# A change to a kernel

A Trainium2 kernel in Tile for eight cores. Each change is traced through the code before it is run; then its result is given, and at the end why.

## The inputs

From the reference program:

~~~python
kernel_name = 'mk_prb_d1_jaxref_r2_11a9bf'
_drawn_inputs = setup_float32
def setup_float32(seed: int=0):
    np.random.seed(seed)
    _w = jnp.asarray
    def _L0_attn_setup():
        import jax, jax.numpy as jnp
        import numpy as np
        B, S, E = (2, 1024, 512)
        H, W_SIZE = (16, 128)
        D = E // H
        key = jax.random.key(0)
        ks = jax.random.split(key, 7)
        std = 1.0 / np.sqrt(E)
        return {'x': jax.random.normal(ks[0], (B, S, E), dtype=jnp.float32), 'Wq': jax.random.normal(ks[1], (E, E), dtype=jnp.float32) * std, 'bq': jax.random.normal(ks[2], (E,), dtype=jnp.float32) * std, 'Wk': jax.random.normal(ks[3], (E, E), dtype=jnp.float32) * std, 'bk': jax.random.normal(ks[4], (E,), dtype=jnp.float32) * std, 'Wv': jax.random.normal(ks[5], (E, E), dtype=jnp.float32) * std, 'bv': jax.random.normal(ks[6], (E,), dtype=jnp.float32) * std}
    _L0_attn_in = _L0_attn_setup()
    def _L0_ffn_setup():
        import math
        import jax, jax.numpy as jnp
        import numpy as np
        CAPACITY_FACTOR = 1.25
        key = jax.random.key(0)
        ks = jax.random.split(key, 5)
        B, S, H, F, E = (4, 2048, 512, 512, 32)
        scale_in = 1.0 / math.sqrt(H)
        scale_mid = 1.0 / math.sqrt(F)
        return {'x': jax.random.normal(ks[0], (B, S, H), dtype=jnp.float32), 'w_router': jax.random.normal(ks[1], (H, E), dtype=jnp.float32) * scale_in, 'w_gate': jax.random.normal(ks[2], (E, H, F), dtype=jnp.float32) * scale_in, 'w_up': jax.random.normal(ks[3], (E, H, F), dtype=jnp.float32) * scale_in, 'w_down': jax.random.normal(ks[4], (E, F, H), dtype=jnp.float32) * scale_mid}
    _L0_ffn_in = _L0_ffn_setup()
    _d = {'L0_attn_x': _L0_attn_in['x'], 'L0_attn_Wq': _L0_attn_in['Wq'], 'L0_attn_bq': _L0_attn_in['bq'], 'L0_attn_Wk': _L0_attn_in['Wk'], 'L0_attn_bk': _L0_attn_in['bk'], 'L0_attn_Wv': _L0_attn_in['Wv'], 'L0_attn_bv': _L0_attn_in['bv'], 'L0_ffn_w_router': _L0_ffn_in['w_router'], 'L0_ffn_w_gate': _L0_ffn_in['w_gate'], 'L0_ffn_w_up': _L0_ffn_in['w_up'], 'L0_ffn_w_down': _L0_ffn_in['w_down']}
    _x0 = _d['L0_attn_x']
    _d['L0_attn_x'] = jax.random.normal(jax.random.fold_in(jax.random.key(0), 1), (8, 1024, 512), dtype=_x0.dtype)
    del _x0
    return _d
def setup_float32(seed=0):
    import zlib
    import numpy as np
    out = dict(_drawn_inputs(seed))
    spreads = {}
    factors = {'L0_attn_Wq': 2.833, 'L0_attn_bq': 8.0, 'L0_attn_bk': 8.0, 'L0_attn_bv': 8.0}
    for name, (base, spread) in spreads.items():
        noise = np.random.default_rng([zlib.crc32(name.encode()), seed]).standard_normal(out[name].shape)
        drawn = base * np.exp(spread * noise) if base else spread * noise
        out[name] = jnp.asarray(drawn.astype(out[name].dtype))
    for name, factor in factors.items():
        out[name] = (out[name] * factor).astype(out[name].dtype)
    return out
def setup_inputs():
    return {k: jnp.asarray(v).astype(jnp.bfloat16) for k, v in setup_float32(0).items()}
~~~

## The kernel

This version passes the check below. Lines that stand in the diff are not repeated here, as marked.

~~~python
from contextlib import ExitStack
import concourse.bass as bass
import concourse.tile as tile
from concourse import mybir
from concourse.kernels.custom_comms.operand import get_peer_info
from concourse.libnrt import ArmIdentity
from concourse.masks import make_identity
BF = mybir.dt.bfloat16
F32 = mybir.dt.float32
I32 = mybir.dt.int32
U32 = mybir.dt.uint32
ALU = mybir.AluOpType
ACTF = mybir.ActivationFunctionType
AX = mybir.AxisListType
P = 128
NB = 8
E = 512
H = 16
D = 32
NE = 32
EL = 4
C = 320
CR = 321
G8 = [list(range(8))]
SCALE = float(D) ** -0.5
CORES = {}
for _k in range(128):
    _a = ArmIdentity(_k, n=128)
    CORES[_a.logical] = _a.pa
def input_shard_spec():
    shard = ("core_a", "core_b", "hbm")
    return {
        "L0_ffn_w_gate": (shard, None, None),
        "L0_ffn_w_up": (shard, None, None),
        "L0_ffn_w_down": (shard, None, None),
    }
def kernel(tc, ins, outs):
    nc = tc.nc
    x = ins["L0_attn_x"]
    out = outs[0]
    xflat = x[:, :, :].rearrange("b s e -> (b s) e")
    oflat = out[:, :, :].rearrange("b s e -> (b s) e")
    pid_sp = nc.sync.partition_id()
    pid_v = nc.vector.partition_id()
    ctx = ExitStack()
    with ctx:
        const = ctx.enter_context(tc.tile_pool(name="const", bufs=1))
        big = ctx.enter_context(tc.tile_pool(name="big", bufs=1))
        work = ctx.enter_context(tc.tile_pool(name="work", bufs=2))
        ppool = ctx.enter_context(tc.tile_pool(name="pp", bufs=4))
        spsum = ctx.enter_context(tc.tile_pool(name="sps", bufs=2, space=bass.MemoryType.PSUM))
# ... lines 52 to 68 stand in the diff
        arena = big.tile([P, 34816], BF, name="arena")
# ... lines 70 to 76 stand in the diff
        c_ref = arena[:, 21760:23040].rearrange("p (g c) -> p g c", c=64)
        eqh = arena[:, 23040:24320].rearrange("p (g c) -> p g c", c=64)
        pl = arena[:, 29696:32256].rearrange("p (k g c) -> p k g c", k=2, c=64)
        def load_experts(els):
            for el in els:
                for k, n in enumerate(("w_gate", "w_up", "w_down")):
                    nc.sync.dma_start(out=wexp[:, el, k], in_=ins["L0_ffn_" + n][el, :, :].rearrange("(t p) f -> p t f", p=P))
        load_experts((0, 1))
        ident = const.tile([P, P], BF, name="ident")
        make_identity(nc, ident[:])
        ones = const.tile([P, P], BF, name="ones")
        nc.vector.memset(ones[:], 1.0)
        warm = const.tile([P, 1], F32, name="warm")
        nc.vector.memset(warm[:], 0.0)
# ... lines 91 to 145 stand in the diff
        wc = const.tile([P, 4, NE], F32, name="wc")
        csb = const.tile([P, NE], F32, name="csb")
        nc.vector.tensor_scalar(out=csb[:], in0=csum[:], scalar1=-1.0 / E, scalar2=None, op0=ALU.mult)
        nc.vector.tensor_tensor(out=wc[:], in0=wr[:], in1=csb[:].unsqueeze(1).to_broadcast([P, 4, NE]), op=ALU.add)
        whi = const.tile([P, 4, NE], BF, name="whi")
        nc.vector.tensor_copy(whi[:], wc[:])
        wlo = const.tile([P, 4, NE], BF, name="wlo")
        nc.vector.tensor_tensor(out=wlo[:], in0=wc[:], in1=whi[:], op=ALU.subtract)
        xT = ppool.tile([P, 4, NB * P], BF, name="xT", tag="pt")
        logit = big.tile([P, NB, NE], F32, name="logit")
        mx = big.tile([P, NB], F32, name="mx")
# ... lines 157 to 185 stand in the diff
        for b in range(NB):
            nc.tensor.matmul(cn[:], lhsT=ones[:, 0:NB], rhs=oneh[:, b, :], start=(b == 0), stop=(b == NB - 1))
        pay = big.tile([NB, P + NE], F32, name="pay")
        nc.vector.tensor_copy(pay[:, 0:P], ct[:])
        nc.vector.tensor_copy(pay[:, P:P + NE], cn[:])
        rec = big.tile([NB, 8, P + NE], F32, name="rec")
        with tc.collective(replica_groups=G8, shared_outs=[rec[:]], sems=1, stream="r") as cc:
# ... lines 193 to 237 stand in the diff
        slb = big.tile([P, 64], F32, name="slb")
        nc.vector.tensor_scalar(out=slb[:], in0=cps[:], scalar1=-512.0, scalar2=slot0[:, 0:1], op0=ALU.mult, op1=ALU.add)
        totm = big.tile([64, 64, EL], BF, name="totm")
        nc.vector.tensor_tensor(out=totm[:], in0=tri[0:64, 0:64].unsqueeze(2).to_broadcast([64, 64, EL]),
                                in1=tot[:].unsqueeze(1).to_broadcast([64, 64, EL]), op=ALU.mult)
# ... lines 243 to 248 stand in the diff
        nc.vector.tensor_reduce(out=red[:], in_=posm[:], axis=AX.X, op=ALU.add)
        sli = big.tile([P, 64], I32, name="sli")
        nc.vector.tensor_tensor(out=sli[:], in0=red[:], in1=slb[:], op=ALU.add)
        loi = big.tile([P, 64], I32, name="loi")
        nc.vector.tensor_scalar(out=loi[:], in0=sli[:], scalar1=63, scalar2=None, op0=ALU.bitwise_and)
        hii = big.tile([P, 64], I32, name="hii")
        nc.vector.tensor_scalar(out=hii[:], in0=sli[:], scalar1=6, scalar2=None, op0=ALU.logical_shift_right)
        lof = big.tile([P, 64], BF, name="lof")
        nc.vector.tensor_copy(lof[:], loi[:])
        hif = big.tile([P, 64], BF, name="hif")
        nc.vector.tensor_copy(hif[:], hii[:])
        nc.vector.tensor_tensor(out=eqh, in0=hif[:].unsqueeze(1).to_broadcast([P, 20, 64]),
# ... lines 261 to 345 stand in the diff
                    nc.tensor.matmul(vs[:], lhsT=selcol[:, jb, :], rhs=v1[:, jb, hh * 8:(hh + 1) * 8, :],
                                     start=(jb == 0), stop=(jb == NB - 1))
# ... lines 348 to 369 stand in the diff
                if jb < NB - 1:
                    nc.gpsimd.affine_select(out=pt[:, hs, 2 * P:3 * P], in_=pt[:, hs, 2 * P:3 * P], pattern=[[0, 8], [-1, P]],
                                            compare_op=ALU.is_ge, fill=1.0, base=0, channel_multiplier=1)
        def pv(ib):
            for hh in range(2):
                po = mm_tile([P, 8, D + 1])
                nc.tensor.matmul(po[:], lhsT=far[:, ib, :], rhs=stk[:, hh, :], start=True, stop=False, skip_group_check=True)
                for hl in range(8):
                    h = hh * 8 + hl
                    for kb in range(max(ib - 1, 0), min(ib + 2, NB)):
                        cc0 = (ib - kb + 1) * P
                        nc.tensor.matmul(po[:, hl, :], lhsT=pts[kb][:, h, cc0:cc0 + P], rhs=v1[:, kb, h, :],
                                         start=False, stop=(hl == 7 and kb == min(ib + 1, NB - 1)), skip_group_check=True)
                ri = work.tile([P, 8, 1], F32, name="ri")
                nc.vector.reciprocal(ri[:], po[:, :, D:D + 1])
                at = work.tile([P, 8, D], F32, name="at")
# ... lines 386 to 415 stand in the diff
                pg = mm_tile([P, C])
                for kt in range(4):
                    nc.tensor.matmul(pg[:], lhsT=wexp[:, el, 0, kt, ft * P:(ft + 1) * P], rhs=xgT[:, kt, el * C:(el + 1) * C],
                                     start=(kt == 0), stop=(kt == 3))
                pu = mm_tile([P, C])
                for kt in range(4):
                    nc.tensor.matmul(pu[:], lhsT=wexp[:, el, 1, kt, ft * P:(ft + 1) * P], rhs=xgT[:, kt, el * C:(el + 1) * C],
                                     start=(kt == 0), stop=(kt == 3))
                th = work.tile([P, C], BF, name="th")
                nc.scalar.activation(out=th[:], in_=pg[:], func=ACTF.Tanh, scale=0.5)
# ... lines 426 to 469 stand in the diff
~~~

## The check

Each version is built for the chip and then run in the instruction-level simulator with its race detector on. The run must end, and the outputs must be finite and agree with the reference within bounds. A version can fail by a data race, a semaphore race, a deadlock, NaN or inf, wrong values, a read of memory that it has not written, or a refusal by the build. The simulator fills memory that was never written with NaN and refuses most reads of bytes that still belong to an earlier tile. Tile gives a tile its slot at its first write; tiles of one tag take their slots in the order in which the code first writes them, while other ready work may be reordered; a deadlock over slots is found when the kernel is built.

## Change 1, to the kernel above

~~~diff
--- before.py
+++ after.py
@@ -52,17 +52,19 @@
         mpsum = ctx.enter_context(tc.tile_pool(name="mps", bufs=4, space=bass.MemoryType.PSUM))
         def mm_tile(shape, dt=F32):
             return mpsum.tile(shape, dt, name="mm", tag="mm")
+        man = ctx.enter_context(tc.manual_schedule(engines={mybir.EngineType.PE, mybir.EngineType.Activation,
+                                                            mybir.EngineType.DVE, mybir.EngineType.Pool}))
+        wr = const.tile([P, 4, NE], BF, name="wr")
+        nc.scalar.dma_start(out=wr[:], in_=ins["L0_ffn_w_router"][:, :].rearrange("(t p) e -> p t e", p=P))
         xs = big.tile([P, NB, E], BF, name="xs")
         for i in range(4):
             nc.sync.dma_start(
                 out=xs[:, 2 * i:2 * i + 2, :],
                 in_=x[bass.ds(pid_sp, 1), i * 256:(i + 1) * 256, :].rearrange("o (n p) e -> p (o n) e", p=P),
             )
-        wr = const.tile([P, 4, NE], BF, name="wr")
-        nc.scalar.dma_start(out=wr[:], in_=ins["L0_ffn_w_router"][:, :].rearrange("(t p) e -> p t e", p=P))
         wall = ppool.tile([P, 3, 4, E], BF, name="wall", tag="pt")
         for m, n in enumerate(("Wq", "Wk", "Wv")):
-            nc.scalar.dma_start(out=wall[:, m], in_=ins["L0_attn_" + n][:, :].rearrange("(t p) k -> p t k", p=P))
+            nc.sync.dma_start(out=wall[:, m], in_=ins["L0_attn_" + n][:, :].rearrange("(t p) k -> p t k", p=P))
         braw = const.tile([16, 3, D], BF, name="braw")
         for m, n in enumerate(("bq", "bk", "bv")):
             nc.sync.dma_start(out=braw[:, m, :], in_=ins["L0_attn_" + n][:].rearrange("(c d) -> c d", d=D))
@@ -70,7 +72,7 @@
         wexp = arena[:, 0:24576].rearrange("p (e m t f) -> p e m t f", e=EL, m=3, t=4)
         xg = arena[:, 24576:29696].rearrange("p (g f) -> p g f", g=10)
         xgT = arena[:, 29696:34816].rearrange("p (t s) -> p t s", t=4)
-        recv = arena[:, 0:32768].rearrange("p (b r f) -> p b r f", b=NB, r=8)
+        recv = arena[:, 18432:34816].rearrange("p (b r f) -> p b r f", b=4, r=8)
         lo_ref = arena[:, 12288:16384].rearrange("p (l c) -> p l c", c=64)
         oh = arena[:, 16384:20480].rearrange("p (l c) -> p l c", c=64)
         hi_ref = arena[:, 20480:21760].rearrange("p (a b c) -> p a b c", b=5, c=64)
@@ -91,55 +93,28 @@
         nc.scalar.activation(out=warm[:], in_=warm[:], func=ACTF.Exp)
         desc32 = const.tile([P, NE], F32, name="desc32")
         nc.gpsimd.iota(desc32[:], pattern=[[-1, NE]], base=NE, channel_multiplier=0, allow_small_or_imprecise_dtypes=True)
+        i8 = const.tile([P, 8], F32, name="i8")
+        nc.gpsimd.iota(i8[:], pattern=[[1, 8]], base=0, channel_multiplier=0, allow_small_or_imprecise_dtypes=True)
+        mhalf = const.tile([P, NB], F32, name="mhalf")
+        nc.gpsimd.memset(mhalf[:], -0.5)
+        tri = const.tile([P, P], BF, name="tri")
+        nc.gpsimd.affine_select(out=tri[:], in_=ones[:], pattern=[[1, P]], compare_op=ALU.is_gt, fill=0.0,
+                                base=0, channel_multiplier=-1)
+        iotap = const.tile([P, 1], F32, name="iotap")
+        nc.gpsimd.iota(iotap[:], pattern=[[0, 1]], base=0, channel_multiplier=1, allow_small_or_imprecise_dtypes=True)
+        nc.gpsimd.iota(lo_ref, pattern=[[1, 64], [0, 64]], base=0, channel_multiplier=0, allow_small_or_imprecise_dtypes=True)
+        nc.gpsimd.iota(hi_ref, pattern=[[8, 4], [1, 5], [0, 64]], base=0, channel_multiplier=0, allow_small_or_imprecise_dtypes=True)
         descb = const.tile([P, NE], BF, name="descb")
         nc.vector.tensor_copy(descb[:], desc32[:])
         identf = const.tile([P, P], F32, name="identf")
         nc.vector.tensor_copy(identf[:], ident[:])
-        tri = const.tile([P, P], BF, name="tri")
-        nc.gpsimd.affine_select(out=tri[:], in_=ones[:], pattern=[[1, P]], compare_op=ALU.is_gt, fill=0.0,
-                                base=0, channel_multiplier=-1)
-        onesf = const.tile([P, P], F32, name="onesf")
-        nc.gpsimd.memset(onesf[:], 1.0)
-        mhalf = const.tile([P, NB], F32, name="mhalf")
-        nc.gpsimd.memset(mhalf[:], -0.5)
         myc = const.tile([P, EL], F32, name="myc")
         nc.vector.tensor_copy(myc[:], desc32[:, bass.ds(pid_v * EL, EL)])
         slot0 = const.tile([P, 1], F32, name="slot0")
         nc.vector.tensor_scalar(out=slot0[:], in0=myc[:, 0:1], scalar1=512.0, scalar2=None, op0=ALU.mult)
-        nc.gpsimd.iota(lo_ref, pattern=[[1, 64], [0, 64]], base=0, channel_multiplier=0, allow_small_or_imprecise_dtypes=True)
-        nc.gpsimd.iota(hi_ref, pattern=[[8, 4], [1, 5], [0, 64]], base=0, channel_multiplier=0, allow_small_or_imprecise_dtypes=True)
-        nc.gpsimd.iota(c_ref, pattern=[[0, 20], [1, 64]], base=0, channel_multiplier=0, allow_small_or_imprecise_dtypes=True)
-        iotap = const.tile([P, 1], F32, name="iotap")
-        nc.gpsimd.iota(iotap[:], pattern=[[0, 1]], base=0, channel_multiplier=1, allow_small_or_imprecise_dtypes=True)
-        i8 = const.tile([P, 8], F32, name="i8")
-        nc.gpsimd.iota(i8[:], pattern=[[1, 8]], base=0, channel_multiplier=0, allow_small_or_imprecise_dtypes=True)
         before = const.tile([P, 8], F32, name="before")
         nc.vector.tensor_copy(before[:, 0:1], i8[:, bass.ds(pid_v, 1)])
         nc.vector.tensor_scalar(out=before[:], in0=i8[:], scalar1=before[:, 0:1], scalar2=None, op0=ALU.is_lt)
-        selcol = const.tile([P, NB, 40], BF, name="selcol")
-        nc.gpsimd.memset(selcol[:], 0.0)
-        for jb in range(NB):
-            nc.gpsimd.memset(selcol[:, jb, jb:jb + 1], 1.0)
-            nc.gpsimd.memset(selcol[:, jb, 32 + jb:33 + jb], 1.0)
-        far8 = const.tile([40, 4, NB], F32, name="far8")
-        nc.gpsimd.memset(far8[:], 0.0)
-        for r0 in (0, 32):
-            nc.gpsimd.iota(far8[r0:r0 + 8, 0, :], pattern=[[1, NB]], base=0, channel_multiplier=-1, allow_small_or_imprecise_dtypes=True)
-            fr = far8[r0:r0 + 8]
-            nc.vector.tensor_tensor(out=fr[:, 1], in0=fr[:, 0], in1=fr[:, 0], op=ALU.mult)
-            nc.vector.tensor_scalar(out=fr[:, 2], in0=fr[:, 1], scalar1=1.5, scalar2=None, op0=ALU.is_ge)
-        far = const.tile([40, NB, P], BF, name="far")
-        nc.vector.tensor_copy(far[:], far8[:, 2, :].unsqueeze(2).to_broadcast([40, NB, P]))
-        def rstd(dst, var, n):
-            nc.gpsimd.tensor_scalar(out=dst, in0=var, scalar1=1e-5, scalar2=None, op0=ALU.add)
-            nc.gpsimd.tensor_tensor(out=dst, in0=dst, in1=mhalf[:, 0:n], op=ALU.pow)
-        evac_n = [0]
-        def evac(dst, src):
-            evac_n[0] += 1
-            if evac_n[0] % 2:
-                nc.vector.tensor_copy(dst, src)
-            else:
-                nc.scalar.copy(dst, src)
         csum = mm_tile([P, NE])
         for kt in range(4):
             nc.tensor.matmul(csum[:], lhsT=ones[:], rhs=wr[:, kt, :], start=(kt == 0), stop=(kt == 3))
@@ -157,29 +132,72 @@
         m2 = big.tile([P, NB], F32, name="m2")
         t0 = big.tile([P, NB, NE], BF, name="t0")
         oneh = big.tile([P, NB, NE], BF, name="oneh")
-        for hf in range(2):
-            lg = mm_tile([P, 4, NE])
-            for b in range(4):
-                blk = 4 * hf + b
-                pt = mm_tile([P, 4, P], BF)
-                for kt in range(4):
-                    nc.tensor.transpose(pt[:, kt, :], xs[:, blk, kt * P:(kt + 1) * P], ident[:])
-                xv = xT[:, :, blk * P:(blk + 1) * P]
-                if b % 2:
-                    nc.vector.tensor_copy(xv, pt[:])
-                else:
-                    nc.scalar.copy(xv, pt[:])
-                for kt in range(4):
-                    for w in (whi, wlo):
-                        nc.tensor.matmul(lg[:, b, :], lhsT=xT[:, kt, blk * P:(blk + 1) * P], rhs=w[:, kt, :],
-                                         start=(kt == 0 and w is whi), stop=(kt == 3 and w is wlo))
+        xn = big.tile([P, NB, E], BF, name="xn", tag="xn")
+        xnT = big.tile([P, 4, NB * P], BF, name="xnT")
+        st = big.tile([P, NB, 6], F32, name="st")
+        mv = big.tile([P, NB, 2], F32, name="mv")
+        rs = big.tile([P, NB], F32, name="rs")
+        lgs = {}
+        def raw_transposes(blk):
+            pt = mm_tile([P, 4, P], BF)
+            for kt in range(4):
+                nc.tensor.transpose(pt[:, kt, :], xs[:, blk, kt * P:(kt + 1) * P], ident[:])
+            nc.scalar.copy(xT[:, :, blk * P:(blk + 1) * P], pt[:])
+        def route(blk):
+            hf, b = divmod(blk, 4)
+            if b == 0:
+                lgs[hf] = spsum.tile([P, 4, NE], F32, name="lg", tag="sp")
+            for kt in range(4):
+                for w in (whi, wlo):
+                    nc.tensor.matmul(lgs[hf][:, b, :], lhsT=xT[:, kt, blk * P:(blk + 1) * P], rhs=w[:, kt, :],
+                                     start=(kt == 0 and w is whi), stop=(kt == 3 and w is wlo))
+        def choose(hf):
+            lg = lgs[hf]
             hs = slice(4 * hf, 4 * hf + 4)
             nc.vector.tensor_reduce(out=mx[:, hs], in_=lg[:], axis=AX.X, op=ALU.max)
             nc.vector.tensor_tensor(out=t0[:, hs], in0=lg[:], in1=mx[:, hs].unsqueeze(2).to_broadcast([P, 4, NE]), op=ALU.is_equal)
-            nc.scalar.copy(logit[:, hs], lg[:])
             nc.vector.tensor_tensor(out=t0[:, hs], in0=t0[:, hs], in1=descb[:].unsqueeze(1).to_broadcast([P, 4, NE]), op=ALU.mult)
             nc.vector.tensor_reduce(out=m2[:, hs], in_=t0[:, hs], axis=AX.X, op=ALU.max)
             nc.vector.tensor_tensor(out=oneh[:, hs], in0=t0[:, hs], in1=m2[:, hs].unsqueeze(2).to_broadcast([P, 4, NE]), op=ALU.is_equal)
+            nc.scalar.copy(logit[:, hs], lg[:])
+        def stats(b):
+            nc.vector.bn_stats(st[:, b, :], xs[:, b, :])
+            nc.vector.bn_aggr(mv[:, b, :], st[:, b, :])
+        def rstd(dst, var, n):
+            nc.gpsimd.tensor_scalar(out=dst, in0=var, scalar1=1e-5, scalar2=None, op0=ALU.add)
+            nc.gpsimd.tensor_tensor(out=dst, in0=dst, in1=mhalf[:, 0:n], op=ALU.pow)
+        def normalise(b):
+            nc.vector.tensor_scalar(out=xn[:, b, :], in0=xs[:, b, :], scalar1=mv[:, b, 0:1], scalar2=rs[:, b:b + 1],
+                                    op0=ALU.subtract, op1=ALU.mult)
+        def xn_transposes(b):
+            pt = mm_tile([P, 4, P], BF)
+            for kt in range(4):
+                nc.tensor.transpose(pt[:, kt, :], xn[:, b, kt * P:(kt + 1) * P], ident[:])
+            nc.scalar.copy(xnT[:, :, b * P:(b + 1) * P], pt[:])
+        wT = ppool.tile([P, 3, 4, E], BF, name="wT", tag="pt")
+        def w_transposes(m, kt):
+            pt = mm_tile([P, 4, P], BF)
+            for et in range(4):
+                nc.tensor.transpose(pt[:, et, :], wall[:, m, et, kt * P:(kt + 1) * P], ident[:])
+            nc.scalar.copy(wT[:, m, kt, :], pt[:].rearrange("p a b -> p (a b)"))
+        raw_transposes(0)
+        raw_transposes(1)
+        for i in range(1, 4):
+            raw_transposes(2 * i)
+            route(2 * i - 2)
+            raw_transposes(2 * i + 1)
+            route(2 * i - 1)
+        stats(0)
+        stats(1)
+        stats(2)
+        stats(3)
+        choose(0)
+        rstd(rs[:, 0:4], mv[:, 0:4, 1], 4)
+        stats(4)
+        stats(5)
+        route(6)
+        route(7)
+        choose(1)
         ct = mm_tile([NB, P])
         nc.tensor.transpose(ct[:], m2[:], identf[:])
         cn = mm_tile([NB, NE])
@@ -193,45 +211,23 @@
             (rs0,) = cc.sems
             cc.remote_dma_broadcast_einops(rec[:], pay[:], remote_sem=rs0, repeat="R p f -> S p R f")
             cc.wait_inc(rs0, 16, acquire=[rec[:]])
-        xn = big.tile([P, NB, E], BF, name="xn", tag="xn")
-        xnT = big.tile([P, 4, NB * P], BF, name="xnT")
-        st = big.tile([P, NB, 6], F32, name="st")
-        mv = big.tile([P, NB, 2], F32, name="mv")
-        rs = big.tile([P, NB], F32, name="rs")
-        for i in range(4):
-            for b in (2 * i, 2 * i + 1):
-                nc.vector.bn_stats(st[:, b, :], xs[:, b, :])
-                nc.vector.bn_aggr(mv[:, b, :], st[:, b, :])
-            rstd(rs[:, 2 * i:2 * i + 2], mv[:, 2 * i:2 * i + 2, 1], 2)
-            for b in (2 * i, 2 * i + 1):
-                nc.vector.tensor_scalar(out=xn[:, b, :], in0=xs[:, b, :], scalar1=mv[:, b, 0:1], scalar2=rs[:, b:b + 1],
-                                        op0=ALU.subtract, op1=ALU.mult)
-                pt = mm_tile([P, 4, P], BF)
-                for kt in range(4):
-                    nc.tensor.transpose(pt[:, kt, :], xn[:, b, kt * P:(kt + 1) * P], ident[:])
-                nc.scalar.copy(xnT[:, :, b * P:(b + 1) * P], pt[:])
-        for b in range(NB):
-            nc.gpsimd.tensor_tensor(out=xs[:, b, :], in0=xs[:, b, :], in1=xn[:, b, :], op=ALU.add)
-        wT = ppool.tile([P, 3, 4, E], BF, name="wT", tag="pt")
-        for m in range(3):
-            for kt in range(4):
-                pt = mm_tile([P, 4, P], BF)
-                for et in range(4):
-                    nc.tensor.transpose(pt[:, et, :], wall[:, m, et, kt * P:(kt + 1) * P], ident[:])
-                nc.scalar.copy(wT[:, m, kt, :], pt[:].rearrange("p a b -> p (a b)"))
-        bias16 = const.tile([P, 3, 16], F32, name="bias16")
-        brep = const.tile([16, 3, 4, D], BF, name="brep")
-        nc.vector.tensor_copy(brep[:], braw[:].unsqueeze(2).to_broadcast([16, 3, 4, D]))
-        for m in range(3):
-            pt = mm_tile([P, 16], BF)
-            nc.tensor.transpose(pt[:], brep[:, m].rearrange("c j d -> c (j d)"), ident[0:16, 0:16])
-            nc.vector.tensor_copy(bias16[:, m, :], pt[:])
+        stats(6)
+        stats(7)
+        rstd(rs[:, 4:8], mv[:, 4:8, 1], 4)
+        nc.gpsimd.iota(c_ref, pattern=[[0, 20], [1, 64]], base=0, channel_multiplier=0, allow_small_or_imprecise_dtypes=True)
+        for kt in range(4):
+            w_transposes(0, kt)
+        for b in range(4):
+            normalise(b)
+        xn_transposes(0)
+        xn_transposes(1)
         cps = mm_tile([P, 64])
         for c in range(8):
             nc.tensor.transpose(cps[:, c * 8:(c + 1) * 8], rec[:, c, 0:P], identf[0:NB, 0:NB])
         eqm = big.tile([P, 64, EL], BF, name="eqm")
         nc.vector.tensor_tensor(out=eqm[:], in0=cps[:].unsqueeze(2).to_broadcast([P, 64, EL]),
                                 in1=myc[:].unsqueeze(1).to_broadcast([P, 64, EL]), op=ALU.is_equal)
+        xn_transposes(2)
         tot = mm_tile([64, EL])
         for el in range(EL):
             nc.tensor.matmul(tot[:, el:el + 1], lhsT=eqm[:, :, el], rhs=ones[:, 0:1], start=True, stop=True)
@@ -243,6 +239,7 @@
         pos = mm_tile([P, 64, EL])
         nc.tensor.matmul(pos[:], lhsT=tri[:], rhs=eqm[:], start=True, stop=False)
         nc.tensor.matmul(pos[:], lhsT=ones[0:64, :], rhs=totm[:], start=False, stop=True)
+        xn_transposes(3)
         posm = big.tile([P, 64, EL], F32, name="posm")
         nc.vector.scalar_tensor_tensor(out=posm[:], in0=pos[:], scalar=511.0, in1=eqm[:], op0=ALU.min, op1=ALU.mult)
         red = big.tile([P, 64], F32, name="red")
@@ -261,85 +258,146 @@
                                 in1=hi_ref.rearrange("p a b c -> p (a b) c"), op=ALU.is_equal)
         nc.vector.tensor_tensor(out=pl[:, 0], in0=eqh, in1=c_ref, op=ALU.mult)
         nc.vector.tensor_scalar(out=pl[:, 1], in0=eqh, scalar1=iotap[:, 0:1], scalar2=None, op0=ALU.mult)
-        tk = mm_tile([P, 2, 10])
-        plv = pl.rearrange("p k (g o) c -> p k g o c", o=2)
         for c0 in range(0, 64, 16):
             nc.vector.tensor_tensor(out=oh[:, :, c0:c0 + 16], in0=lof[:, c0:c0 + 16].unsqueeze(1).to_broadcast([P, 64, 16]),
                                     in1=lo_ref[:, :, c0:c0 + 16], op=ALU.is_equal)
-            for c in range(c0, c0 + 16):
-                for o in range(2):
-                    nc.tensor.matmul(tk[64 * o:64 * o + 64], lhsT=oh[:, :, c], rhs=plv[:, :, :, o, c], start=(c == 0), stop=(c == 63))
-        tks = big.tile([P, 10], F32, name="tks")
-        nc.vector.tensor_copy(tks[:], tk[:, 1])
+            normalise(4 + c0 // 16)
+            xn_transposes(4 + c0 // 16)
+        for kt in range(4):
+            w_transposes(1, kt)
+        bias16 = const.tile([P, 3, 16], F32, name="bias16")
+        brep = const.tile([16, 3, 4, D], BF, name="brep")
+        nc.scalar.copy(brep[:], braw[:].unsqueeze(2).to_broadcast([16, 3, 4, D]))
+        bp = mm_tile([P, 3, 16], BF)
+        for m in range(3):
+            nc.tensor.transpose(bp[:, m, :], brep[:, m].rearrange("c j d -> c (j d)"), ident[0:16, 0:16])
+        nc.scalar.copy(bias16[:], bp[:])
+        comb = const.tile([40, 2, 10], F32, name="comb")
+        nc.gpsimd.memset(comb[:], 0.0)
+        nc.gpsimd.affine_select(out=comb[:], in_=comb[:], pattern=[[-1, 2], [-2, 10]], compare_op=ALU.not_equal, fill=128.0,
+                                base=0, channel_multiplier=1)
+        nc.gpsimd.affine_select(out=comb[:], in_=comb[:], pattern=[[-1, 2], [-2, 10]], compare_op=ALU.not_equal, fill=1.0,
+                                base=-20, channel_multiplier=1)
+        plv = pl.rearrange("p k g c -> p (k g) c")
+        tk = mm_tile([40, 64])
+        for c in range(64):
+            nc.tensor.matmul(tk[:], lhsT=plv[:, :, c], rhs=oh[:, :, c], start=(c == 0), stop=(c == 63))
+        tks = big.tile([40, 64], F32, name="tks")
+        nc.vector.tensor_copy(tks[:], tk[:])
+        ti = mm_tile([P, 10])
+        for o in range(2):
+            nc.tensor.matmul(ti[64 * o:64 * o + 64, :], lhsT=tks[:], rhs=comb[:, o, :], start=True, stop=True)
         idx = big.tile([P, 10], U32, name="idx")
-        nc.vector.scalar_tensor_tensor(out=idx[:], in0=tk[:, 0], scalar=128.0, in1=tks[:], op0=ALU.mult, op1=ALU.add)
+        nc.vector.tensor_copy(idx[:], ti[:])
         load_experts((2, 3))
-        for g in range(10):
-            nc.gpsimd.indirect_dma_start(out=xg[:, g, :], out_offset=None, in_=xflat,
-                                         in_offset=bass.IndirectOffsetOnAxis(ap=idx[:, g:g + 1], axis=0))
+        stm = big.tile([P, 10, 6], F32, name="stm")
+        mvm = big.tile([P, 10, 2], F32, name="mvm")
+        rsm = big.tile([P, 10], F32, name="rsm")
+        def gather(g0, g1):
+            for g in range(g0, g1):
+                nc.gpsimd.indirect_dma_start(out=xg[:, g, :], out_offset=None, in_=xflat,
+                                             in_offset=bass.IndirectOffsetOnAxis(ap=idx[:, g:g + 1], axis=0))
+        def row_stats(g0, g1):
+            for g in range(g0, g1):
+                nc.vector.bn_stats(stm[:, g, :], xg[:, g, :])
+                nc.vector.bn_aggr(mvm[:, g, :], stm[:, g, :])
+            rstd(rsm[:, g0:g1], mvm[:, g0:g1, 1], g1 - g0)
+        def row_transposes(g0, g1):
+            for g in range(g0, g1):
+                xq = work.tile([P, E], BF, name="xq", bufs=3)
+                nc.vector.tensor_scalar(out=xq[:], in0=xg[:, g, :], scalar1=mvm[:, g, 0:1], scalar2=rsm[:, g:g + 1],
+                                        op0=ALU.subtract, op1=ALU.mult)
+                pt = mm_tile([P, 4, P], BF)
+                for kt in range(4):
+                    nc.tensor.transpose(pt[:, kt, :], xq[:, kt * P:(kt + 1) * P], ident[:])
+                nc.vector.tensor_copy(xgT[:, :, g * P:(g + 1) * P], pt[:])
         qT = big.tile([P, 4, NB * P], BF, name="qT")
         kT = big.tile([P, 4, NB * P], BF, name="kT")
-        vT = big.tile([P, 4, NB * P], BF, name="vT", tag="xn")
         xv = xnT[:].rearrange("p k (q j t) -> p k q j t", q=4, j=4)
-        for m, dst in ((0, qT), (1, kT), (2, vT)):
+        def project(m, dst, c0):
             dv = dst[:].rearrange("p q (t c) -> p c q t", c=16)
-            for c0 in range(0, 16, 2):
-                pt = mm_tile([P, 2, 4, 64])
-                for c2 in range(2):
-                    for kt in range(4):
-                        for j in range(4):
-                            nc.tensor.matmul(pt[32 * j:32 * j + 32, c2, :, :],
-                                             lhsT=wT[:, m, kt, (c0 + c2) * D:(c0 + c2 + 1) * D],
-                                             rhs=xv[:, kt, :, j, :], start=(kt == 0), stop=(kt == 3))
-                for c2 in range(2):
-                    c = c0 + c2
-                    if c2 or c0 % 4:
-                        nc.scalar.activation(out=dv[:, c], in_=pt[:, c2], func=ACTF.Identity, bias=bias16[:, m, c:c + 1])
-                    else:
-                        nc.vector.tensor_scalar(out=dv[:, c], in0=pt[:, c2], scalar1=bias16[:, m, c:c + 1], scalar2=None, op0=ALU.add)
-        v1 = big.tile([P, NB, H, D + 1], BF, name="v1")
-        nc.gpsimd.memset(v1[:, :, :, D:D + 1], 1.0)
-        for jb in range(NB):
-            pt = mm_tile([P, 4, P], BF)
-            for q in range(4):
-                nc.tensor.transpose(pt[:, q, :], vT[:, q, jb * P:(jb + 1) * P], ident[:])
-            evac(v1[:, jb, :, 0:D], pt[:].rearrange("p q (j d) -> p (q j) d", d=D))
+            pt = mm_tile([P, 2, 4, 64])
+            for c2 in range(2):
+                for kt in range(4):
+                    for j in range(4):
+                        nc.tensor.matmul(pt[32 * j:32 * j + 32, c2, :, :],
+                                         lhsT=wT[:, m, kt, (c0 + c2) * D:(c0 + c2 + 1) * D],
+                                         rhs=xv[:, kt, :, j, :], start=(kt == 0), stop=(kt == 3))
+            for c2 in range(2):
+                c = c0 + c2
+                if c2 or c0 % 4:
+                    nc.scalar.activation(out=dv[:, c], in_=pt[:, c2], func=ACTF.Identity, bias=bias16[:, m, c:c + 1])
+                else:
+                    nc.vector.tensor_scalar(out=dv[:, c], in0=pt[:, c2], scalar1=bias16[:, m, c:c + 1], scalar2=None, op0=ALU.add)
+        gather(0, 5)
+        selcol = const.tile([P, NB, 40], BF, name="selcol")
+        nc.gpsimd.memset(selcol[:], 0.0)
+        for r0 in (0, 32):
+            nc.gpsimd.affine_select(out=selcol[:], in_=selcol[:], pattern=[[1, NB], [-1, 40]], compare_op=ALU.not_equal, fill=1.0,
+                                    base=r0, channel_multiplier=0)
+        for c0 in range(0, 16, 2):
+            project(0, qT, c0)
+        for c0 in range(0, 6, 2):
+            project(1, kT, c0)
+        for kt in range(4):
+            w_transposes(2, kt)
+        row_stats(0, 3)
+        gather(5, 8)
+        row_stats(3, 5)
+        gather(8, 10)
+        for c0 in range(6, 16, 2):
+            project(1, kT, c0)
         pc = mm_tile([P, NB, NE])
         for b in range(NB - 1):
             nc.tensor.matmul(pc[:, b + 1:NB, :], lhsT=ones[:],
                              rhs=oneh[:, b:b + 1, :].to_broadcast([P, NB - 1 - b, NE]),
                              start=(b == 0), stop=False, skip_group_check=True)
+        nc.tensor.matmul(pc[:], lhsT=tri[:], rhs=oneh[:], start=False, stop=True, skip_group_check=True)
+        onesf = const.tile([1, P], F32, name="onesf")
+        nc.vector.memset(onesf[:], 1.0)
         cb = big.tile([1, 8, NE], F32, name="cb")
-        nc.vector.tensor_tensor(out=cb[:], in0=rec[0:1, :, P:P + NE], in1=before[0:1, :].unsqueeze(2).to_broadcast([1, 8, NE]), op=ALU.mult)
         cbs = big.tile([1, NE], F32, name="cbs")
-        nc.vector.tensor_reduce(out=cbs[:], in_=cb[:].rearrange("p c e -> p e c"), axis=AX.X, op=ALU.add)
-        bmy = mm_tile([P, NE])
-        nc.tensor.matmul(bmy[:], lhsT=onesf[0:1, :], rhs=cbs[:], start=True, stop=True)
-        nc.tensor.matmul(pc[:], lhsT=tri[:], rhs=oneh[:], start=False, stop=True, skip_group_check=True)
         bmys = big.tile([P, 1, NE], F32, name="bmys")
-        nc.vector.tensor_copy(bmys[:, 0], bmy[:])
         selp = big.tile([P, NB, NE], F32, name="selp")
-        nc.vector.tensor_tensor(out=selp[:], in0=pc[:], in1=bmys[:].to_broadcast([P, NB, NE]), op=ALU.add)
-        nc.vector.tensor_tensor(out=selp[:], in0=selp[:], in1=oneh[:], op=ALU.mult)
         gpos = big.tile([P, NB], F32, name="gpos")
-        nc.vector.tensor_reduce(out=gpos[:], in_=selp[:], axis=AX.X, op=ALU.add)
-        nc.vector.tensor_scalar(out=gpos[:], in0=gpos[:], scalar1=float(C), scalar2=float(CR * NE), op0=ALU.min, op1=ALU.add)
         yrow = big.tile([P, NB], U32, name="yrow")
-        nc.vector.scalar_tensor_tensor(out=yrow[:], in0=m2[:], scalar=-float(CR), in1=gpos[:], op0=ALU.mult, op1=ALU.add)
-        ex = selp
-        nc.vector.tensor_tensor(out=ex[:], in0=logit[:], in1=mx[:].unsqueeze(2).to_broadcast([P, NB, NE]), op=ALU.subtract)
-        nc.vector.tensor_tensor(out=ex[:], in0=ex[:], in1=rs[:].unsqueeze(2).to_broadcast([P, NB, NE]), op=ALU.mult)
-        nc.scalar.activation(out=ex[:], in_=ex[:], func=ACTF.Exp)
         gs = big.tile([P, NB], F32, name="gs")
-        nc.vector.tensor_reduce(out=gs[:], in_=ex[:], axis=AX.X, op=ALU.add)
         gate = big.tile([P, NB], F32, name="gate")
-        nc.vector.reciprocal(gate[:], gs[:])
+        def result_rows():
+            nc.vector.tensor_tensor(out=cb[:], in0=rec[0:1, :, P:P + NE], in1=before[0:1, :].unsqueeze(2).to_broadcast([1, 8, NE]), op=ALU.mult)
+            nc.vector.tensor_reduce(out=cbs[:], in_=cb[:].rearrange("p c e -> p e c"), axis=AX.X, op=ALU.add)
+            bmy = mm_tile([P, NE])
+            nc.tensor.matmul(bmy[:], lhsT=onesf[:], rhs=cbs[:], start=True, stop=True)
+            nc.vector.tensor_copy(bmys[:, 0], bmy[:])
+            nc.vector.tensor_tensor(out=selp[:], in0=pc[:], in1=bmys[:].to_broadcast([P, NB, NE]), op=ALU.add)
+            nc.vector.tensor_tensor(out=selp[:], in0=selp[:], in1=oneh[:], op=ALU.mult)
+            nc.vector.tensor_reduce(out=gpos[:], in_=selp[:], axis=AX.X, op=ALU.add)
+            nc.vector.tensor_scalar(out=gpos[:], in0=gpos[:], scalar1=float(C), scalar2=float(CR * NE), op0=ALU.min, op1=ALU.add)
+            nc.vector.scalar_tensor_tensor(out=yrow[:], in0=m2[:], scalar=-float(CR), in1=gpos[:], op0=ALU.mult, op1=ALU.add)
+            ex = selp
+            nc.vector.tensor_tensor(out=ex[:], in0=logit[:], in1=mx[:].unsqueeze(2).to_broadcast([P, NB, NE]), op=ALU.subtract)
+            nc.vector.tensor_tensor(out=ex[:], in0=ex[:], in1=rs[:].unsqueeze(2).to_broadcast([P, NB, NE]), op=ALU.mult)
+            nc.scalar.activation(out=ex[:], in_=ex[:], func=ACTF.Exp)
+            nc.vector.tensor_reduce(out=gs[:], in_=ex[:], axis=AX.X, op=ALU.add)
+            nc.vector.reciprocal(gate[:], gs[:])
+        far8 = const.tile([40, 3, NB], F32, name="far8")
+        far = const.tile([40, NB, P], BF, name="far")
         stk = const.tile([40, 2, 8 * (D + 1)], BF, name="stk")
         hi40 = const.tile([40, 2, 8 * (D + 1)], BF, name="hi40")
+        v1 = big.tile([P, NB, H, D + 1], BF, name="v1")
         base = xs
         pts = {}
+        def far_mask():
+            nc.gpsimd.memset(far8[:], 0.0)
+            nc.gpsimd.memset(stk[:], 0.0)
+            nc.gpsimd.memset(v1[:, :, :, D:D + 1], 1.0)
+            for r0 in (0, 32):
+                nc.gpsimd.iota(far8[r0:r0 + 8, 0, :], pattern=[[1, NB]], base=0, channel_multiplier=-1, allow_small_or_imprecise_dtypes=True)
+                fr = far8[r0:r0 + 8]
+                nc.gpsimd.tensor_tensor(out=fr[:, 1], in0=fr[:, 0], in1=fr[:, 0], op=ALU.mult)
+                nc.gpsimd.tensor_scalar(out=fr[:, 2], in0=fr[:, 1], scalar1=1.5, scalar2=None, op0=ALU.is_ge)
+            nc.vector.tensor_copy(far[:], far8[:, 2, :].unsqueeze(2).to_broadcast([40, NB, P]))
         def far_sums():
-            nc.gpsimd.memset(stk[:], 0.0)
             for hh in range(2):
                 vs = mm_tile([40, 8 * (D + 1)])
                 for jb in range(NB):
@@ -348,22 +406,27 @@
                 nc.vector.tensor_copy(hi40[:, hh, :], vs[:])
                 nc.vector.tensor_copy(stk[0:8, hh, :], hi40[0:8, hh, :])
                 nc.vector.tensor_tensor(out=stk[32:40, hh, :], in0=vs[32:40, :], in1=hi40[32:40, hh, :], op=ALU.subtract)
-        def s_unit(jb, hp):
+        def p_tile(jb):
+            if 4 <= jb < 7:
+                return arena[:, (jb - 4) * 6144:(jb - 3) * 6144].rearrange("p (h i) -> p h i", h=H)
+            t = ppool.tile([P, H, 3 * P], BF, name="pt", tag="pt")
+            return t[:]
+        def s_pair(jb, q):
             i0 = max(jb - 1, 0)
             n = (min(jb + 2, NB) - i0) * P
-            if hp == 0:
-                pts[jb] = ppool.tile([P, H, 3 * P], BF, name="pt", tag="pt")
+            if q == 0:
+                pts[jb] = p_tile(jb)
             pt = pts[jb]
-            sp = spsum.tile([P, 2, 512], F32, name="sp")
-            for r in range(2):
-                h = 2 * hp + r
-                pr = (h % 4) * D
-                nc.tensor.matmul(sp[:, r, 0:n], lhsT=kT[pr:pr + D, h // 4, jb * P:(jb + 1) * P],
-                                 rhs=qT[pr:pr + D, h // 4, i0 * P:i0 * P + n], start=True, stop=True)
+            sps = [spsum.tile([P, 2, 512], F32, name="sp", tag="sp") for _ in range(2)]
+            for r in range(4):
+                nc.tensor.matmul(sps[r // 2][:, r % 2, 0:n], lhsT=kT[r * D:(r + 1) * D, q, jb * P:(jb + 1) * P],
+                                 rhs=qT[r * D:(r + 1) * D, q, i0 * P:i0 * P + n], start=True, stop=True)
             c0 = (i0 - jb + 1) * P
-            nc.scalar.activation(out=pt[:, 2 * hp:2 * hp + 2, c0:c0 + n], in_=sp[:, :, 0:n], func=ACTF.Exp, scale=SCALE)
-            if hp % 4 == 3:
-                hs = slice(2 * hp - 6, 2 * hp + 2)
+            for u in range(2):
+                h = 4 * q + 2 * u
+                nc.scalar.activation(out=pt[:, h:h + 2, c0:c0 + n], in_=sps[u][:, :, 0:n], func=ACTF.Exp, scale=SCALE)
+            if q % 2:
+                hs = slice(4 * q - 4, 4 * q + 4)
                 if jb > 0:
                     nc.gpsimd.affine_select(out=pt[:, hs, 0:P], in_=pt[:, hs, 0:P], pattern=[[0, 8], [1, P]],
                                             compare_op=ALU.is_gt, fill=1.0, base=0, channel_multiplier=-1)
@@ -386,30 +449,20 @@
                 nc.vector.tensor_tensor(out=at[:], in0=po[:, :, 0:D], in1=ri[:].to_broadcast([P, 8, D]), op=ALU.mult)
                 bs = base[:, ib, hh * 256:(hh + 1) * 256]
                 nc.vector.tensor_tensor(out=bs, in0=at[:].rearrange("p h d -> p (h d)"), in1=bs, op=ALU.add)
-        s_todo = [(jb, hp) for jb in range(NB) for hp in range(H // 2)]
-        def s_some(n):
+        s_todo = [(jb, q) for jb in range(NB) for q in range(4)]
+        def s_some(n=1):
             for _ in range(n):
                 if s_todo:
-                    s_unit(*s_todo.pop(0))
+                    s_pair(*s_todo.pop(0))
         ybuf = nc.dram_tensor("ybuf", [8, EL, CR, E], BF)
-        done = 0
-        stm = big.tile([P, 10, 6], F32, name="stm")
-        mvm = big.tile([P, 10, 2], F32, name="mvm")
-        rsm = big.tile([P, 10], F32, name="rsm")
+        row_transposes(0, 3)
+        row_stats(5, 8)
+        result_rows()
+        for b in range(NB):
+            nc.gpsimd.tensor_tensor(out=xs[:, b, :], in0=xs[:, b, :], in1=xn[:, b, :], op=ALU.add)
+        far_mask()
+        S_IN_MOE = 12
         for el in range(EL):
-            g1 = (el * C + C - 1) // P
-            for g in range(done, g1 + 1):
-                xq = work.tile([P, E], BF, name="xq", bufs=3)
-                nc.vector.bn_stats(stm[:, g, :], xg[:, g, :])
-                nc.vector.bn_aggr(mvm[:, g, :], stm[:, g, :])
-                rstd(rsm[:, g:g + 1], mvm[:, g, 1:2], 1)
-                nc.vector.tensor_scalar(out=xq[:], in0=xg[:, g, :], scalar1=mvm[:, g, 0:1], scalar2=rsm[:, g:g + 1],
-                                        op0=ALU.subtract, op1=ALU.mult)
-                pt = mm_tile([P, 4, P], BF)
-                for kt in range(4):
-                    nc.tensor.transpose(pt[:, kt, :], xq[:, kt * P:(kt + 1) * P], ident[:])
-                evac(xgT[:, :, g * P:(g + 1) * P], pt[:])
-            done = g1 + 1
             hT = work.tile([P, 4, CR], BF, name="hT")
             nc.vector.memset(hT[:, :, C:CR], 0.0)
             for ft in range(4):
@@ -426,44 +479,65 @@
                 sg = work.tile([P, C], BF, name="sg")
                 nc.vector.scalar_tensor_tensor(out=sg[:], in0=th[:], scalar=1.0, in1=pg[:], op0=ALU.add, op1=ALU.mult)
                 nc.vector.scalar_tensor_tensor(out=hT[:, ft, 0:C], in0=sg[:], scalar=0.5, in1=pu[:], op0=ALU.mult, op1=ALU.mult)
-                if el > 0:
-                    s_some(2)
+                if ft < 3:
+                    s_some()
+                if ft == 1 and el == 0:
+                    row_stats(8, 10)
+            if el < EL - 1:
+                row_transposes(*((3, 5), (5, 8), (8, 10))[el])
             ys = work.tile([107, 3, E], BF, name="ys")
             hv = hT[:].rearrange("p t (m c) -> p t c m", c=3)
             for c in range(3):
                 py = mm_tile([P, E])
                 for ft in range(4):
                     nc.tensor.matmul(py[0:107, :], lhsT=hv[:, ft, c, :], rhs=wexp[:, el, 2, ft, :], start=(ft == 0), stop=(ft == 3))
-                evac(ys[:, c, :], py[0:107, :])
+                if c == 1:
+                    nc.scalar.copy(ys[:, c, :], py[0:107, :])
+                else:
+                    nc.vector.tensor_copy(ys[:, c, :], py[0:107, :])
             dst = ybuf[:, el, :, :].rearrange("r (m c) h -> r m (c h)", c=3)
             with tc.collective(replica_groups=G8, shared_outs=[dst], sems=1, stream="y") as cc:
                 (s,) = cc.sems
                 cc.remote_dma_broadcast_einops(dst, ys[:].rearrange("p c h -> p (c h)"), remote_sem=s,
                                                repeat="R p f -> S R p f")
                 cc.wait_inc(s, 16, acquire=[dst])
+        vT = big.tile([P, 4, NB * P], BF, name="vT", tag="xn")
+        for c0 in range(0, 16, 2):
+            project(2, vT, c0)
+            s_some()
+        for jb in range(NB):
+            pt = mm_tile([P, 4, P], BF)
+            for q in range(4):
+                nc.tensor.transpose(pt[:, q, :], vT[:, q, jb * P:(jb + 1) * P], ident[:])
+            nc.vector.tensor_copy(v1[:, jb, :, 0:D], pt[:].rearrange("p q (j d) -> p (q j) d", d=D))
+        far_sums()
         yg = big.tile([P, NB, E], BF, name="yg", tag="xn")
         for b in range(NB):
             nc.gpsimd.indirect_dma_start(out=yg[:, b, :], out_offset=None, in_=ybuf[:, :, :, :].rearrange("r e s h -> (r e s) h"),
                                          in_offset=bass.IndirectOffsetOnAxis(ap=yrow[:, b:b + 1], axis=0))
-        far_sums()
+        def finish_tile(cc, s, ib):
+            bs = base[:, ib, :]
+            nc.vector.scalar_tensor_tensor(out=bs, in0=yg[:, ib, :], scalar=gate[:, ib:ib + 1], in1=bs, op0=ALU.mult, op1=ALU.add)
+            for arm in tc.SwitchCoreId([mybir.EngineType.Pool], n=128):
+                rank = arm.logical % 8
+                root = arm.logical - rank
+                to = get_peer_info(arm.pa, CORES[root])
+                cc.remote_dma(recv[:, ib % 4, rank, :], bs, remote_sem=s, pid=to.peer_pid, routing_id=to.peer_routing_id,
+                              dma_engine_mask=to.peer_dma_mask)
+                if rank == 0:
+                    n = sum(bin(get_peer_info(CORES[root + k], arm.pa).peer_dma_mask).count("1") for k in range(8))
+                    cc.wait_inc(s, n, acquire=[recv[:, ib % 4]])
+            (nc.sync if ib % 2 else nc.scalar).dma_start(out=out[:, ib * P:(ib + 1) * P, :].rearrange("b p e -> p b e"), in_=recv[:, ib % 4])
         pv_done = 0
-        with tc.collective(replica_groups=G8, shared_outs=[recv], sems=8, stream="o") as cc:
-            for ib in range(NB):
-                while pv_done < min(ib + 2, NB):
-                    while s_todo and s_todo[0][0] <= pv_done + 1:
-                        s_some(1)
-                    pv(pv_done)
-                    pv_done += 1
-                bs = base[:, ib, :]
-                nc.vector.scalar_tensor_tensor(out=bs, in0=yg[:, ib, :], scalar=gate[:, ib:ib + 1], in1=bs, op0=ALU.mult, op1=ALU.add)
-                s = cc.sems[ib]
-                for arm in tc.SwitchCoreId([mybir.EngineType.Pool], n=128):
-                    rank = arm.logical % 8
-                    root = arm.logical - rank
-                    to = get_peer_info(arm.pa, CORES[root])
-                    cc.remote_dma(recv[:, ib, rank, :], bs, remote_sem=s, pid=to.peer_pid, routing_id=to.peer_routing_id,
-                                  dma_engine_mask=to.peer_dma_mask)
-                    if rank == 0:
-                        n = sum(bin(get_peer_info(CORES[root + k], arm.pa).peer_dma_mask).count("1") for k in range(8))
-                        cc.wait_inc(s, n, acquire=[recv[:, ib]])
-                (nc.sync if ib % 2 else nc.scalar).dma_start(out=out[:, ib * P:(ib + 1) * P, :].rearrange("b p e -> p b e"), in_=recv[:, ib])
+        for ib0, n in ((0, 4), (4, 2), (6, 2)):
+            ibs = range(ib0, ib0 + n)
+            with tc.collective(replica_groups=G8, shared_outs=[recv[:, ib0 % 4:ib0 % 4 + n]], sems=n, stream="o",
+                               alternate_barrier_sems=(ib0 == 4)) as cc:
+                for ib in ibs:
+                    while pv_done <= ib:
+                        while s_todo and s_todo[0][0] <= pv_done + 1:
+                            s_some()
+                        pv(pv_done)
+                        pv_done += 1
+                        s_some(2)
+                    finish_tile(cc, cc.sems[ib - ib0], ib)
~~~

### Trace

1. The hunks, in order.
- Hunk 1 enters `tc.manual_schedule` for PE, Activation, DVE and Pool, loads `wr` first, and moves the `wall` loads to `nc.sync`.
- Hunk 2 makes `recv` four blocks at arena 18432:34816.
- Hunk 3 reorders the constants and drops the early `selcol`, `far8`, `onesf` and `evac`.
- Hunk 4 splits routing into functions, puts `lg` in `spsum` under tag `sp`, and moves `xn`, `xnT`, `st`, `mv`, `rs` and `wT` earlier.
- Hunks 5 to 7 interleave statistics, normalising and transposes with the slot computation.
- Hunk 8 rebuilds `tk` as [40,64] with `comb`, splits the gathers, makes `project` a function that runs Q and K there and V later, and wraps `result_rows` and `far_mask`.
- Hunk 9 adds `p_tile` and `s_pair`.
- Hunks 10 and 11 spread score units over the experts, put the V projection after them, and split the output into three collectives.

2. PSUM. `sp` is [P,2,512] F32, 4 KiB or two banks, times two slots: four banks. `mm` has four slots of one bank. The total is eight, and `lg` at 512 B fits within an `sp` slot. Closed by `bufs=2` and `bufs=4`.

3. Does routing block on `sp`? `lgs[0]` and `lgs[1]` take the two slots. `choose(0)` and `choose(1)` read them with DVE and with `nc.scalar.copy(logit[:, hs], lg[:])`, all before the first `s_pair`. Both slots are free by then.

4. `tk`: `plv` is [P,40,64], so lhsT has 40 columns and the output has 40 rows. Rows 0..19 hold `eqh*c` and rows 20..39 hold `eqh*p`. `comb[q,o,g]` is 128 where q = o+2g and 1 where q-20 = o+2g. Output row 64*o+l then gets 128*c+p for group 2g+o, the same index as before. Closed.

5. `selcol`: value 1 where `r0 + jb - col == 0`, so columns jb and 32+jb. This equals the removed memsets. `far8` now has 3 planes, and indices 0, 1 and 2 are used. `stk` and the ones column of `v1` are set in `far_mask`, before `far_sums`. Closed.

6. Arena. `lo_ref` (12288:16384) and `oh` (16384:20480) lie in experts 2 and 3, and `load_experts((2, 3))` follows the `tk` loop. `p_tile(4..6)` covers 0:18432, which is experts 0 to 2, after the expert loop. `recv` at 18432:34816 covers expert 3, `xg` and `xgT`, all last read in the expert loop. The ranges of `p_tile` and `recv` meet at 18432 without overlap. Closed.

7. Tag `pt` in `ppool`, `bufs=4`. First writes in order are `wall`, `xT`, `wT`, then the `p_tile` tiles. Sizes are 12288, 8192, 12288 and 12288 bytes, so a slot is 12288. `wall` is last read by `w_transposes(2, kt)`, before the expert loop; `xT` is last read by `route(7)`. The last read of `wT` is now `project(2, vT, 14)`, after the expert loop. That is new: formerly all projections preceded every `s_unit`.

8. Count of score units. In the expert loop `if ft < 3: s_some()` runs with no condition on `el`, once per ft 0, 1, 2, so 3 x 4 = 12 pairs. `s_todo` has four q per jb, so these are jb 0, 1 and 2 in full. This agrees with `S_IN_MOE = 12`. Slots then: `pts[0]` in the unused fourth slot, `pts[1]` and `pts[2]` in those of `wall` and `xT`, and `wT` in its own. All four are occupied.

9. Can any of the four be released early? `pts[0]`, `pts[1]` and `pts[2]` are read by `pv(...)`, in `rhs`-side matmuls with `lhsT=pts[kb][:, h, cc0:cc0 + P]`. The first `pv` call stands under `while pv_done <= ib`, after the V projection, after `far_sums()` and after the yg gathers. So only `wT` can give up a slot before then, and only after the whole V loop.

10. The V loop: `for c0 in range(0, 16, 2): project(2, vT, c0)` then `s_some()`. First trip: `project(2, vT, 0)`, then pair (3,0). For jb = 3, `4 <= jb < 7` is false, so `p_tile(3)` is a fifth claim on tag `pt`. Its first write is the Activation instruction `nc.scalar.activation(out=pt[:, h:h + 2, c0:c0 + n], ... func=ACTF.Exp ...)`. It must wait for `wT` to be released, which waits for the matmuls of `project(2, vT, 14)`.

11. Can PE reach those matmuls with that Exp held? PE order: project c0=0, pair (3,0) into both `sp` slots, project c0=2, pair (3,1), project c0=4, and so on. Pair (3,1) needs new `sp` tiles. Both are held by pair (3,0) until its two Exp instructions read them, and these are held for the slot. So PE stops at pair (3,1) and projects c0=4 to 14 are never issued.

12. Does another path break the circle? On Activation, the evacuations of `project(2, vT, 2)` (`c2 or c0 % 4` is true, so both on `nc.scalar`) stand behind the held Exp as well. Reordering could push the later projects ahead, but the new `manual_schedule` names both PE and Activation, so the written order governs those two engines. The Trainium skill's PSUM page also gives strict FIFO for ScalarE, and its TensorE page lets only weight loads move ahead of matmuls, so the chip itself would not help. The arena tiles start at jb = 4, one tile too late for this loop.

13. Do earlier places stop first? Gathers 0..4 precede `row_stats(0, 3)` and `row_stats(3, 5)`; gathers 5..7 precede `row_stats(5, 8)`; 8 and 9 precede `row_stats(8, 10)`. `row_transposes(3, 5)` in el=0 precedes el=1, which needs rows to 639, that is groups to 4. El=2 needs groups to 7, and el=3 to 9; these come from (5, 8) and (8, 10). No cycle there. `vT` under tag `xn` waits for the Pool additions that read `xn`, written before the expert loop, so that closes.

14. The final collectives reuse `recv[:, ib % 4]` after the output DMA of the earlier block, with `alternate_barrier_sems=(ib0 == 4)`. How the barriers behave is the builder's matter and cannot be settled from the printed lines. They stand after the V loop in any case.

15. Weighing: the circle is Exp of pair (3,0) waiting for the slot of `wT`, `wT` waiting for projects c0=4 to 14, these waiting in PE order behind pair (3,1), and that pair waiting for the `sp` tiles that the Exp reads. It needs no particular timing, given the fixed order, and a slot deadlock is found at build. The remaining doubt is whether `manual_schedule` permits a reordering that would free it. The forecast is a deadlock over the slots of tag `pt`.

Verdict before the run: it deadlocks (chance of passing: 7 in 100).

### Result

The version deadlocked.

~~~text
concourse.bass_interp.DeadlockException: Deadlock detected!
Tile pt_1905 (needed by I-1912, InstActivation from kernel.py::427) is waiting for a slot of tag 'pt' (without tag= or offset=, a tile's tag is its name) of pool 'pp' (bufs=4); all of that tag's slots are held by pt_1354, pt_1516, pt_1685, wT_197.
Tile sp_1949 (needed by I-1951, InstMatmult from kernel.py::422) is waiting for a slot of tag 'sp' (without tag= or offset=, a tile's tag is its name) of pool 'sps' (bufs=2); all of that tag's slots are held by sp_1906, sp_1907.
If the tiles on a line above must be live at the same time, raise bufs= for their tag or give some of them another tag.
Core 0, ins I-1913, InstActivation from kernel.py::427 deadlocked waiting for instruction I-1912, InstActivation from kernel.py::427 to start in instruction I-1913
Core 0, ins I-1947, InstActivation from kernel.py::329 deadlocked waiting for instruction I-1913, InstActivation from kernel.py::427 to start in instruction I-1947
Core 0, ins I-1948, InstActivation from kernel.py::329 deadlocked waiting for instruction I-1947, InstActivation from kernel.py::329 to start in instruction I-1948
Core 0, ins I-1952, InstMatmult from kernel.py::422 deadlocked waiting for instruction I-1951, InstMatmult from kernel.py::422 to start in instruction I-1952
Core 0, ins I-1953, InstMatmult from kernel.py::422 deadlocked waiting for instruction I-1952, InstMatmult from kernel.py::422 to start in instruction I-1953
Core 0, ins I-1955, InstActivation from kernel.py::427 deadlocked waiting for instruction I-1951, InstMatmult from kernel.py::422 to complete in instruction I-1955
Core 0, ins I-1955, InstActivation from kernel.py::427 deadlocked waiting for instruction I-1952, InstMa
~~~

## Trying a fix

Steps 10 to 12 found this fault: pt_1905, needed by I-1912, is p_tile(3), refused while wT_197 holds a slot; sp_1949 is pair (3,1), refused behind sp_1906 and sp_1907. The message is cut. The repair must give jb 3 storage free before the V loop; moving the arena window keeps the interleaving.

~~~diff
--- before.py
+++ after.py
@@ -408,6 +408,6 @@
                 nc.vector.tensor_tensor(out=stk[32:40, hh, :], in0=vs[32:40, :], in1=hi40[32:40, hh, :], op=ALU.subtract)
         def p_tile(jb):
-            if 4 <= jb < 7:
-                return arena[:, (jb - 4) * 6144:(jb - 3) * 6144].rearrange("p (h i) -> p h i", h=H)
+            if 3 <= jb < 6:
+                return arena[:, (jb - 3) * 6144:(jb - 2) * 6144].rearrange("p (h i) -> p h i", h=H)
             t = ppool.tile([P, H, 3 * P], BF, name="pt", tag="pt")
             return t[:]
~~~

The V loop's eight pairs are jb 3 and 4, now in arena 0:12288, whose experts 0 and 1 are finished. Jb 5 ends at 18432, where recv begins. Jb 6 claims its slot after pv(2) is written, when the V loop has released wT; jb 7 follows pv(4) and takes the slot pts[0] left at pv(1). Space is unchanged. The remaining risk is a fault hidden in the three output collectives, which reuse recv. Chance of passing: 83 in 100.

The patched version passed the check.

The run confirms the moved window: pairs (3,0) to (3,3) no longer claim a `pt` slot inside the V loop, and no fault in the output collectives showed; nothing was run on a chip. The patch cures the fault and adds no order for its sake. The score pairs stay between the V projections. Dropping `s_some()` from that loop is another place to mend, so storage for jb 3 before the V loop is one repair and not the only one, although the try says that the repair must give it. Dropping the call would give up the interleaving in that loop; no run tested it.

## Why change 1 failed

The rule comes from the code and the message: under a fixed engine order, a write cannot wait for a slot that only instructions behind it can free. Before the change every projection, and so every reader of `wT`, was written before the first `s_unit`, so no claim by a score tile stood ahead of the reads that release `wT`.

On a chip. The build stops while the instructions are being ordered, so no program exists and nothing reaches a chip.

The trace in hindsight. The forecast was right, by the real cause. Steps 8 to 11 decided it.

Step 1 is false in its numbering: the diff has ten hunks, not eleven. The `tk`, `comb`, `project`, `result_rows` and `far_mask` changes stand in hunk 7, `p_tile` and `s_pair` in hunk 8, and the expert loop, the V projection and the output in hunks 9 and 10. Step 9 calls the matmuls of `pv` `rhs`-side, while `pts[kb]` is their `lhsT`, as its own quotation shows. Neither slip touches the cause.

Step 15 left open whether `manual_schedule` allows a reordering that would free the held Exp; the result settles that it did not here. Step 14 left the three output collectives and the reuse of `recv[:, ib % 4]` open; that code stands unchanged in the patched version, which passed the check.

To carry over. When the first write of a tile is placed ahead of the last reader of another tile of its slot tag under a fixed engine order, count the live tiles of that tag at that write. If no slot is free, check that the reader freeing the needed slot does not stand behind that write, whether on the same engine or through other engines and slots, such as PSUM tiles that the held instruction must read first.
